# A change to a kernel

A Trainium2 kernel in raw Bass. Each change is traced through the code before it is run; then its result is given, and at the end why.

## The inputs

From the reference program:

~~~python
kernel_name = 'mk_flamingo_gated_d1_seqx_r4_a57a69'
~~~

The reference program's inputs, by name, type and shape:

~~~text
x: float32 [1, 2048, 256]
ctx_1024: float32 [1, 1601, 256]
mask_1x1xSxS2_bk0: bool [1, 1, 2048, 1601]
g_xattn: float32 [1]
g_ffn: float32 [1]
L0_xattn_Wq: float32 [256, 1024]
L0_xattn_Wk: float32 [256, 1024]
L0_xattn_Wv: float32 [256, 1024]
L0_xattn_Wo: float32 [1024, 256]
L0_ffn_Wg: float32 [8, 256]
L0_ffn_W1: float32 [8, 512, 256]
L0_ffn_W2: float32 [8, 512, 256]
L0_ffn_W3: float32 [8, 256, 512]
~~~

## The kernel

This version passes the check below. Parts that the changes do not touch are left out, as marked.

~~~python
from contextlib import ExitStack
import concourse.bass as bass
from concourse import mybir
F32 = mybir.dt.float32
BF16 = mybir.dt.bfloat16
I32 = mybir.dt.int32
U8 = mybir.dt.uint8
ALU = mybir.AluOpType
ACT = mybir.ActivationFunctionType
AX = mybir.AxisListType
P = 128
S = 2048
SK = 1601
D = 256
H = 16
HD = 64
KT = D // P
NT = S // P
HP = H // 2
GT = 4
GQ = GT * P
NR = NT // GT
CHUNKS = NR * HP
DUOS = CHUNKS * GT
NB = 4
BK = 400
LASTK = SK - (NB - 1) * BK
LAST0 = (NB - 1) * BK
LASTP = 404
NS = 4
STRIP = 101
SKP = LAST0 + LASTP
VW = HD + 1
BLOCKS = 13
PW = BLOCKS * 32
REGROUP = 16
TAIL = LASTK - (NS - 1) * P
RING_P = 8
MASKED = float(2.0 ** 125)
EPS = 1e-5
NE = 8
FH = 512
HT = FH // P
REGION = S + P
FULL = 2 * S // P
NG = FULL + NE - 1
NSCHED = NG
NOWHERE = NE * REGION
W_COL, ID_COL, XW = D, D + 1, D + 2
RSQRT_BITS = float(0x5f3759df)
RING = 8
N1 = 2 * RING
PHASES = ((0, RING), (RING, N1), (N1, NG))
EW = 3 * KT * FH
CN = GT + 1
MASK_DMAS = 4
MT = NT // MASK_DMAS
ROUTE0 = HP * GT + 15
LAST_STAGE = 29
BESIDE = ((0, 1, 2, 3), (4, 5, 6, 7), (8, 9, 10), (12, 13, 14), (15, 16), (17, 18, 19, 20, 21), (22, 23), (24, 25), (26, 27), (28, 29))
SCHED_TILES = {2: (1, range(0, 12)), 3: (1, range(12, 24)), 7: (2, range(0, 11)), 8: (2, range(11, 22))}
SCHED_STEP = 103
LAST_DUO = DUOS - GT
PRE = 6
K_STEPS = {0: 2, 6: 3, 7: 4, 8: 5, 10: 6, 12: 7}
BURST = 24
QUERIES_T = HP
XN_STEP = 20
LAST_WO = DUOS + 10
STEPS_FAST = DUOS + 12
def block_of(b):
    last = b == NB - 1
    return b * BK, LASTK if last else BK, STRIP if last else BK // NS
def build(nc, x, ctxT, mask, g_xattn, g_ffn, Wq, Wk, Wv, Wo, WgT, W1T, W2T, W3T, out):
    with ExitStack() as ctx:
        def sb(name, shape, dt, scope=ctx):
            return scope.enter_context(nc.sbuf_tensor(name, shape, dt))
        def psum(name):
            return ctx.enter_context(nc.psum_tensor(name, [P, 512], F32))
        def sem(name):
            return ctx.enter_context(nc.semaphore(name))
# ... lines 82 to 84 left out
        before = sb("before", [P, P], F32)
# ... lines 86 to 113 left out
        place_f = sb("place_f", [P, GT, NE], F32)
        place = sb("place", [P, 2, GT], I32)
        with ExitStack() as filling:
            xn_late = sb("xn_late", [P, NT - GT, D], F32, filling)
        rows = sb("rows", [P, 2, GT, XW], F32)
        rowsT = sb("rowsT", [P, GT, KT, P], F32)
        wo_sb = sb("wo_sb", [P, HP, D], F32)
        base = sb("base", [1, NE], F32)
        total = sb("total", [1, NE], F32)
        has_tile = sb("has_tile", [1, NE, NT], F32)
        in_all = sb("in_all", [1, NE], F32)
        used = sb("used", [1, NE], F32)
        used_rows = sb("used_rows", [1, NE], F32)
        sums = sb("sums", [1, 3, NE], F32)
        leap = sb("leap", [1, NE], F32)
        sched_f = sb("sched_f", [1, 2, NSCHED - N1, NE], F32)
        sched_s = sb("sched_s", [1, 2, NSCHED - N1], F32)
        n_tiles = sb("n_tiles", [1, 2], I32)
        sched = sb("sched", [1, 2, NSCHED], I32)
        pad_row = sb("pad_row", [1, NE], I32)
        with ExitStack() as attn:
            xnT = sb("xnT", [P, KT, S], F32, attn)
            wq_sb = sb("wq_sb", [P, KT, H * HD], F32, attn)
            with ExitStack() as fast:
                biases = sb("biases", [P, NT, LASTK], BF16, fast)
                kT = sb("kT", [P, HP, LASTK], F32, fast)
                qT = sb("qT", [P, 2, GQ], F32, fast)
                v_sb = sb("v_sb", [P, NS, H, HD], F32, fast)
                with ExitStack() as early:
                    mask8 = sb("mask8", [P, NT, SKP], U8, early)
                probsT = sb("probsT", [P, 2, NS, 4, 2, P], F32, fast)
                blocksT = sb("blocksT", [P, 2, BLOCKS, 2, P], F32, fast)
                ctx_last = sb("ctx_last", [P, KT, LASTP], F32, fast)
# ... lines 147 to 181 left out
            yg = sb("yg", [P, 3, D], F32, ffn)
# ... lines 183 to 222 left out
        rowsT_ps, rowsT_ready = sem("rowsT_ps"), sem("rowsT_ready")
        logits_ps, logits_ready = sem("logits_ps"), sem("logits_ready")
        gap_ready, exp_gap_ready, denom_ready, weigher_ready = (
            sem("gap_ready"), sem("exp_gap_ready"), sem("denom_ready"), sem("weigher_ready"))
        both_ready, counts_ps, counts_ready = sem("both_ready"), sem("counts_ps"), sem("counts_ready")
        chosen_step, routed, route = sem("chosen_step"), sem("routed"), sem("route")
        sched_ready, pads_made, pad_rows_ready = sem("sched_ready"), sem("pads_made"), sem("pad_rows_ready")
        scattered, padded = sem("scattered"), sem("padded")
        expert_in = [sem(f"expert{e}_in") for e in range(NE)]
        experts_ready = sem("experts_ready")
        xg_in = [sem(f"xg{n}_in") for n in range(RING)]
        xgT_ready = sem("xgT_ready")
        h1_ps, h2_ps, silu_ready, gated_ready = sem("h1_ps"), sem("h2_ps"), sem("silu_ready"), sem("gated_ready")
        gatedT_ps, gatedT_ready = sem("gatedT_ps"), sem("gatedT_ready")
        y_ps, y_ready = sem("y_ps"), sem("y_ready")
        ids_ready, added = sem("ids_ready"), sem("added")
        wg_in = sem("wg_in")
        x_regrouped = nc.dram_tensor("x_regrouped", (NOWHERE + P, XW), F32, kind="Internal").ap()
        block = ctx.enter_context(nc.Block())
        def beside(n):
            return BESIDE[n] if n < len(BESIDE) else ()
        def first(n, count):
            return isinstance(n, int) and n < count
        def write_pads(eng, e0, e1):
            eng.wait_ge(pads_made, 2)
            eng.wait_ge(pad_rows_ready, 1)
            for e in range(e0, e1):
                row = eng.value_load(pad_row[0:1, e:e + 1], min_val=0, max_val=(NE - 1) * REGION + S)
                eng.dma_start(x_regrouped[bass.ds(row, P), :], pads[:, :]).then_inc(padded, 16)
        def load_expert(eng, e):
            for n, w, k in ((0, W1T, KT), (1, W2T, KT), (2, W3T, HT)):
                eng.dma_start(w_sb[:, e, n * KT * FH:(n + 1) * KT * FH].rearrange("p (k n) -> p k n", k=k),
                              w[e].rearrange("(k p) n -> p k n", p=P)).then_inc(expert_in[e], 16)
        def tiles_there(eng):
            eng.wait_ge(sched_ready, 7)
            return eng.value_load(n_tiles[0:1, 0:1], min_val=FULL, max_val=NG)
        def last_tile(eng):
            return eng.value_load(n_tiles[0:1, 1:2], min_val=FULL - 1, max_val=NG - 1)
        def table(eng, row, s, top_value):
            return eng.value_load(sched[0:1, row, bass.ds(s, 1)], min_val=0, max_val=top_value)
        def scores_bank(u):
            return ps_s[u % 4] if u < 2 * BURST else (ps_s + ps_t)[(u - 2 * BURST) % 5]
# ... lines 265 to 285 left out
        def q_bank(c):
            return ps_a if c < QUERIES_T else ps_t[1]
        def wo_bank(g, half):
            return ps_s[2 + half] if g == CHUNKS // 2 - 1 else ps_a
        def half_bank(r, half):
            return ps_s[2] if isinstance(r, int) and r == NR - 1 and half == 1 else ps_a
        def last_block_only(eng):
            eng.wait_ge(flag_ready, 1)
            return eng.value_load(plainflag[0:1, 0:1], min_val=0, max_val=1) == 1
        def group_of(n):
            r = (n - ROUTE0) // (HP * GT)
            s = (n - ROUTE0) % (HP * GT)
            return (r, s) if 0 <= r < NR - 1 and s <= LAST_STAGE else (None, None)
        def counts_bank(r):
            return ps_o if isinstance(r, int) and r == NR - 2 else ps_a
        def turned_banks(d):
            return ((ps_s[3], ps_t[1]), (ps_t[0], ps_s[0]), (ps_s[1], ps_s[2]), (ps_s[3], ps_t[1]))[d - LAST_DUO]
        def pv_bank(c):
            return ps_s[0] if c == CHUNKS - 1 else ps_o
        def regroup(eng, c, g, b):
            strips = len(range(g, BLOCKS, 4))
            eng.dma_start(probsT[32 * g:32 * g + 32, c % 2, 0:strips, b, :, :],
                          blocksT[32 * b:32 * b + 32, c % 2, g::4, :, :]).then_inc(probsT_in[c % 2], 16)
        CTX_WK = 16 * 2
        LAST_STRIP = (NS - 1) * P
        SCHED_OPS = 24
        ENGINES = 4
        CONSTS = 10
        @block.sync
        def _(sp):
            def load_x(g):
                sp.dma_start(xs[:, GT * g:GT * g + GT, :], x[g * GQ:(g + 1) * GQ, :].rearrange("(t p) d -> p t d", p=P))\
                  .then_inc(x_in[g], 16)
            def load_half(w_tile, w, half, done):
                c0, c1 = half * H * HD // 2, (half + 1) * H * HD // 2
                sp.dma_start(w_tile[:, :, c0:c1], w[:, c0:c1].rearrange("(k p) n -> p k n", p=P)).then_inc(done, 16)
            def load_mask(c):
                sp.dma_start(mask8[:, c * MT:(c + 1) * MT, 0:SK], mask[c * MT * P:(c + 1) * MT * P, :]
                             .rearrange("(t p) k -> p t k", p=P)).then_inc(mask_in[c], 16)
# ... lines 325 to 341 left out
            def store(g):
                sp.wait_ge(group_added, g + 1)
                sp.dma_start(out[g * GQ:(g + 1) * GQ, :].rearrange("(t p) d -> p t d", p=P),
                             xs[:, GT * g:GT * g + GT, :]).then_inc(stored[g], 16)
            def expert_there(e):
                sp.wait_ge(expert_in[e], 48)
                sp.nop().then_inc(experts_ready, 1)
            def load_tile(i, k):
                s = RING * i + k
                if not first(s, RING):
                    sp.wait_ge(y_ready, s - RING + 2)
                row = table(sp, 0, s, NOWHERE)
                tile = x_regrouped[bass.ds(row, P), :]
                for q in range(4):
                    sp.dma_start(xg_blocks[32 * q:32 * q + 32, k % RING, :, :],
                                 tile[:, q * D // 4:(q + 1) * D // 4].rearrange("(b j) n -> j b n", j=32))\
                      .then_inc(xg_in[k % RING], 16)
                sp.dma_start(xw[:, bass.ds(s, 1), :].squeeze(1), tile[:, D:]).then_inc(xg_in[k % RING], 16)
# ... lines 360 to 422 left out
                    sp.dma_start(g_mask8[:, :], mask[bass.ts(i, P), :]).then_inc(g_mask_in, 16)
                sp.wait_ge(attention_done, ENGINES)
                for g in range(NR - 1):
                    store(g)
                for e in range(NE):
                    load_expert(sp, e)
                    expert_there(e)
                sp.wait_ge(sched_ready, 2)
                sp.wait_ge(scattered, 16 * 2 * GT * (NR - 1))
                for k in range(RING):
                    load_tile(0, k)
                later_tiles()
            there = tiles_there(sp)
            for n in range(NR + 1):
                sp.wait_ge(stored[n], 16)
            sp.wait_ge(added, 16 * FULL)
            for s in range(FULL, NG):
                sp.wait_ge(xg_in[s % RING], 16 * 5 * (s // RING + 1))
                with sp.If(there > s):
                    sp.wait_ge(added, 16 * (s + 1))
        @block.gpsimd
        def _(pool):
            pool.memset(mask8[:, :, SKP - 4:], 0).then_inc(mask_pad, 1)
            pool.memset(ident[:, :], 0.0).then_inc(const_ready, 1)
            pool.wait_ge(const_ready, 1)
            pool.affine_select(out=ident[:, :], in_=ident[:, :], compare_op=ALU.not_equal, fill=1.0, base=0,
                               pattern=[[-1, P]], channel_multiplier=1).then_inc(const_ready, 1)
            pool.memset(probs[:, :, LASTK:], 0.0).then_inc(pads_set, 1)
            pool.memset(v_sb[:, NS - 1, :, :], 0.0).then_inc(pads_ready, 1)
            pool.memset(both[:, 0:GT, :], 0.0).then_inc(pads_ready, 1)
            pool.memset(used[:, :], 0.0).then_inc(pads_ready, 1)
            pool.memset(used_rows[:, :], 0.0).then_inc(pads_ready, 1)
            pool.memset(ones[:, :], 1.0).then_inc(const_ready, 1)
            pool.memset(pads[:, :], 0.0).then_inc(pads_made, 1)
            pool.memset(before[:, :], 1.0).then_inc(const_ready, 1)
# ... lines 458 to 465 left out
            def mask_biases(c):
                pool.wait_ge(mask_in[c], 16)
                pool.tensor_scalar(biases[:, c * MT:(c + 1) * MT, :], mask8[:, c * MT:(c + 1) * MT, LAST0:SK],
                                   -MASKED, MASKED, ALU.mult, ALU.add).then_inc(biases_ready, 1)
            pool.wait_ge(pads_made, 1)
            pool.wait_ge(const_ready, CONSTS)
            pool.tensor_copy(pads[:, ID_COL:], row_no[:, NT:]).then_inc(pads_made, 1)
            pool.tensor_scalar(taken[:, :], number[:, :], float(REGION), None, ALU.mult).then_inc(pads_made, 1)
            pool.wait_ge(pads_made, 3)
            STEPS = 12
            def routing(r, s):
                def step(ins, n):
                    ins.then_inc(pool_step, 1)
                    pool.wait_ge(pool_step, STEPS * r + n)
                    if not isinstance(r, int):
                        pool.sem_inc(carried, 1)
                def per_tile(v):
                    return v.unsqueeze(1).to_broadcast([P, GT, NE])
# ... lines 484 to 511 left out
                for n in range(each * (s - 22), each * (s - 21)):
                    if 0 <= n < 2 * GT:
                        t, c = divmod(n, 2)
                        pool.indirect_dma_start(out=x_regrouped,
                                                out_offset=bass.IndirectOffsetOnAxis(ap=place[:, c, t:t + 1], axis=0),
                                                in_=rows[:, c, t, :], in_offset=None).then_inc(scattered, 16)
            def scale(d):
                pool.wait_ge(inv_ready, d + 1)
                u = 2 * d % RING_P
                duo = probs[:, u:u + 2, 0:LASTK]
                pool.tensor_tensor(duo, duo, inv_sum[:, u:u + 2].unsqueeze(2).to_broadcast([P, 2, LASTK]), ALU.mult)\
                    .then_inc(scaled, 1)
            def step_of(n):
# ... lines 525 to 533 left out
                r, s = group_of(n)
                if r is not None:
                    routing(r, s)
            for n in range(PRE):
                step_of(n)
            def fast_attention():
                for n in range(PRE, STEPS_FAST):
                    step_of(n)
                pool.wait_ge(scaled, DUOS)
            def full_attention():
                settled(pool)
                pool.memset(g_ctxT[:, :, SK:], 0.0).then_inc(g_pads, 1)
                pool.memset(g_v[:, :, :, HD:], 1.0).then_inc(g_pads, 1)
                pool.memset(g_probs[:, :, SK:], 0.0).then_inc(g_pads, 1)
                pool.wait_ge(g_pads, 3)
                pool.nop().then_inc(attention_done, 1)
                with pool.Fori(0, NR - 1) as r:
                    for s in range(LAST_STAGE + 1):
                        routing(r, s)
                    pool.wait_ge(scattered, 16 * 2 * GT * r + 16 * 2 * GT)
                    pool.sem_inc(rows_free, 1)
            def experts():
                def add_rows(s, slot, buf):
                    pool.wait_ge(y_ready, s + 2)
                    pool.wait_ge(ids_ready, s + 1)
                    if not first(s, 1):
                        pool.wait_ge(added, 16 * s)
                    if not isinstance(s, int):
                        pool.sem_inc(carried, 1)
                    pool.indirect_dma_start(out=out, out_offset=bass.IndirectOffsetOnAxis(ap=ids[:, slot:slot + 1], axis=0),
                                            in_=yg[:, buf, :], in_offset=None, compute_op=ALU.add).then_inc(added, 16)
                def add_tile(i, k):
                    add_rows(RING * i + k, k, k % 2)
                for n in range(NR - 1):
                    pool.wait_ge(stored[n], 16)
                for n in range(N1):
                    for s in beside(n):
                        routing(NR - 1, s)
                    add_tile(n // RING, n % RING)
                for n in (NR - 1, NR):
                    pool.wait_ge(stored[n], 16)
                with pool.Fori(N1 // RING, FULL // RING - 1) as i:
                    for k in range(RING):
                        add_tile(i, k)
                for s in range(FULL - RING, FULL - 1):
                    add_tile(s // RING, s % RING)
                there = tiles_there(pool)
                for s in range(FULL, NG):
                    with pool.If(there > s):
                        add_tile((s - 1) // RING, (s - 1) % RING)
                add_rows(last_tile(pool), RING, 2)
            with pool.If(last_block_only(pool)):
                fast_attention()
                experts()
            with pool.Else():
                full_attention()
                experts()
        @block.scalar
        def _(act):
            def gates_tanh():
                act.wait_ge(g_in, 32)
                act.activation(tanh_g[:, :], gates[:, :], ACT.Tanh).then_inc(tanh_ready, 1)
            def keys(p):
                act.wait_ge(k_ps, p + 1)
                act.mul(kT[:, p, :], (ps_s[p] if p < 2 else ps_t[p % 2])[:, 0:LASTK], -1.0).then_inc(k_ready, 1)
            def queries(c):
                act.wait_ge(q_ps, c + 1)
                act.copy(qT[:, c % 2, :], q_bank(c)[:, :]).then_inc(q_ready, 1)
            def move_xnT(c):
                act.wait_ge(xnT_ps, c + 1)
                act.copy(xnT[:, c % 2, c // 2 * GQ:(c // 2 + 1) * GQ], ps_t[c % 2][:, :]).then_inc(xnT_ready, 1)
            def mask_words(c):
                act.wait_ge(mask_in[c], 16)
                if c >= 1:
                    act.wait_ge(words_seen, c)
                words = mask8[:, c * MT:(c + 1) * MT, :].bitcast(I32)
                act.activation(blocksT[:, 1, 0:5, :, :].rearrange("p c u n -> p (c u n)")[:, 0:MT * LAST0 // 4]
                               .rearrange("p (t n) -> p t n", t=MT), words[:, :, 0:LAST0 // 4], ACT.Copy,
                               accum_out=word_max[:, 0, c:c + 1]).then_inc(words_seen, 1)
# ... lines 613 to 627 left out
            def exps(d):
                for u in (2 * d, 2 * d + 1):
                    b = u % RING_P
                    act.wait_ge(masked_ready, u + 1)
                    act.activation(probs[:, b, 0:LASTK], probs[:, b, 0:LASTK], ACT.Exp, bias=neg_max[:, b:b + 1],
                                   scale=-1.0, accum_out=sum_exp[:, b:b + 1]).then_inc(probs_ready, 1)
            def values(c):
                s, half = c // 2, c % 2
                w = TAIL if s == NS - 1 else P
                act.wait_ge(pads_ready, 2)
                act.wait_ge(v_ps, c + 1)
                act.copy(v_sb[0:w, s, 8 * half:8 * half + 8, :],
                         ps_o[0:w, :].rearrange("p (h d) -> p h d", h=8)).then_inc(v_ready, 1)
            def outputs(c):
                act.wait_ge(pv_ready, c + 1)
                if c >= 4:
                    act.wait_ge(wo_ps, 2 * ((c - 4) // 2) + 2)
                act.copy(oT[:, c % 4, :].rearrange("p (t b n) -> p t b n", t=GT, b=4),
                         pv_bank(c)[:, :].rearrange("p (b t n) -> p t b n", b=4, t=GT)).then_inc(oT_ready, 1)
            def move_turned(d):
                act.wait_ge(turned_ps, d - LAST_DUO + 1)
                bank, c, t = turned_banks(d)[1], CHUNKS - 1, d % GT
                act.copy(probsT[:, c % 2, 0:NS - 1, :, 1, 32 * t:32 * t + 32],
                         bank[:, 0:LAST_STRIP].rearrange("p (s b j) -> p s b j", s=NS - 1, b=4)).then_inc(turned[1], 1)
                act.copy(probsT[0:32, c % 2, NS - 1, :, 1, 32 * t:32 * t + 32],
                         bank[0:32, LAST_STRIP:].rearrange("p (b j) -> p b j", b=4)).then_inc(turned[1], 1)
# ... lines 654 to 697 left out
            def fast_attention():
                for n in range(PRE, STEPS_FAST):
                    step_of(n)
                act.wait_ge(probs_ready, 2 * DUOS)
                act.wait_ge(oT_ready, CHUNKS)
# ... lines 703 to 743 left out
            def experts():
                def silu_of(s):
                    act.wait_ge(h1_ps, s + 1)
                    if not (isinstance(s, int) and s == 0):
                        act.wait_ge(gated_ready, s)
                    act.activation(silu[:, :], ps_s[0][:, :], ACT.Silu).then_inc(silu_ready, 1)
                def copy_gatedT(s):
                    act.wait_ge(gatedT_ps, s + 1)
                    if not (isinstance(s, int) and s == 0):
                        act.wait_ge(y_ps, s + 1)
                    act.copy(gatedT[:, :, :], ps_t[0][:, :].rearrange("p (k n) -> p k n", k=HT)).then_inc(gatedT_ready, 1)
                def ffn_tile(i, k):
                    s = RING * i + k
                    copy_gatedT(s)
                    silu_of(s + 1)
                act.sem_inc(gatedT_ready, 1)
                silu_of(0)
                for n in range(N1):
                    for s in beside(n):
                        routing(NR - 1, s)
                    ffn_tile(n // RING, n % RING)
                with act.Fori(N1 // RING, FULL // RING - 1) as i:
                    for k in range(RING):
                        ffn_tile(i, k)
                for s in range(FULL - RING, FULL - 1):
                    ffn_tile(s // RING, s % RING)
                there = tiles_there(act)
                for s in range(FULL, NG):
                    with act.If(there > s):
                        ffn_tile((s - 1) // RING, (s - 1) % RING)
                copy_gatedT(last_tile(act))
# ... lines 775 to 781 left out
        def _(dve):
            def rsqrt(n, inv, t, a, values, counter, done):
                if n > 0:
                    dve.wait_ge(counter, done + n)
                if n == 0:
                    ins = dve.tensor_scalar(t, values, EPS, None, ALU.add)
# ... lines 788 to 796 left out
            def statistics(t0, t1):
                for t in range(t0, t1):
                    dve.wait_ge(x_in[t // GT], 16)
                    dve.bn_stats(halves[:, t, :], xs[:, t, :]).then_inc(ln_stat, 1)
            def mean_and_rsqrt(t0, t1, done):
                dve.wait_ge(ln_stat, t0 + t1)
                for t in range(t0, t1):
                    dve.bn_aggr(mean_var[:, t, :], halves[:, t, :]).then_inc(ln_stat, 1)
                dve.wait_ge(ln_stat, 2 * t1)
                for n in range(11):
                    rsqrt(n, stat[:, 0, t0:t1], stat[:, 1, t0:t1], stat[:, 2, t0:t1], mean_var[:, t0:t1, 1], ln, done)
                dve.wait_ge(ln, done + 11)
            def normalise(t):
                row = xn[:, t, :] if t < GT else xn_late[:, t - GT, :]
                dve.tensor_scalar(row, xs[:, t, :], mean_var[:, t, 0:1], stat[:, 0, t:t + 1], ALU.subtract, ALU.mult)\
                   .then_inc(xn_ready, 1)
            def mask_words(c):
                dve.wait_ge(mask_in[c], 16)
                words = mask8[:, c * MT:(c + 1) * MT, :].bitcast(I32)
                dve.tensor_reduce(word_max[:, 1, c * MT:(c + 1) * MT], words[:, :, LAST0 // 4:], AX.X, ALU.max)\
                   .then_inc(mask_seen, 1)
# ... lines 818 to 822 left out
            def mask_flag():
                dve.wait_ge(mask_seen, MASK_DMAS)
                dve.wait_ge(words_seen, MASK_DMAS)
                dve.tensor_reduce(rowflag[:, 0:1], word_max[:, 0, 0:MASK_DMAS], AX.X, ALU.max).then_inc(flag_step, 1)
                dve.tensor_reduce(rowflag[:, 1:2], word_max[:, 1, :], AX.X, ALU.min).then_inc(flag_step, 1)
                dve.wait_ge(flag_step, 2)
                dve.tensor_scalar(rowflag[:, 2:3], rowflag[:, 0:1], 0.0, None, ALU.is_equal).then_inc(flag_step, 1)
                dve.tensor_scalar(rowflag[:, 3:4], rowflag[:, 1:2], 0.0, None, ALU.is_gt).then_inc(flag_step, 1)
                dve.wait_ge(flag_step, 4)
                dve.tensor_tensor(rowflag[:, 0:1], rowflag[:, 2:3], rowflag[:, 3:4], ALU.mult).then_inc(flag_step, 1)
            def flag_everywhere():
                dve.wait_ge(flag_sum, 1)
                dve.tensor_scalar(plainflag[:, :], ps_t[1][0:1, 0:1], float(P), None, ALU.is_equal).then_inc(flag_ready, 1)
            def choose_experts(r, n):
                def spread(v):
                    return v.unsqueeze(2).to_broadcast([P, GT, NE])
# ... lines 839 to 858 left out
            def routing(r, s):
# ... lines 860 to 877 left out
                if s in (6, 7):
# ... lines 879 to 886 left out
                    for t in (2 * s - 12, 2 * s - 11):
                        row = rows[:, 0, t, 0:D].rearrange("p (q h i) -> p h q i", q=4, h=KT)
                        dve.tensor_scalar(row, xs[:, bass.ds(GT * r + t, 1), :].squeeze(1).rearrange("p (h q i) -> p h q i", h=KT, q=4),
                                          r_mean_var[:, t, 0:1], var[:, 0, t:t + 1], ALU.subtract, ALU.mult)\
                           .then_inc(rows_ready, 1)
                if 13 <= s < 16:
                    for n in range(4 * (s - 13), min(4 * (s - 12), 11)):
                        choose_experts(r, n)
                if s == 16:
                    dve.wait_ge(chosen_step, 11 * r + 11)
                    if isinstance(r, int) and r == 0:
                        dve.wait_ge(pads_ready, 2)
                    dve.tensor_tensor(both[:, GT:, :], chosen[:, 0, :, :], chosen[:, 1, :, :], ALU.add).then_inc(both_ready, 1)
                    dve.tensor_tensor(gap[:, 0, :], top[:, 1, :], top[:, 0, :], ALU.subtract).then_inc(gap_ready, 1)
                    dve.wait_ge(both_ready, 3 * r + 1)
                    dve.tensor_tensor(pairs[:, 0:2 * GT - 1, :], both[:, 0:2 * GT - 1, :], both[:, 1:, :], ALU.add).then_inc(both_ready, 1)
                    dve.wait_ge(both_ready, 3 * r + 2)
                    if not isinstance(r, int):
                        dve.sem_inc(carried, 1)
                    dve.tensor_tensor(counts[:, :, :], pairs[:, 0:CN, :], pairs[:, 2:2 + CN, :], ALU.add).then_inc(both_ready, 1)
                if s == 18:
                    dve.wait_ge(exp_gap_ready, r + 1)
                    dve.tensor_scalar(gap[:, 2, :], gap[:, 1, :], 1.0, None, ALU.add).then_inc(denom_ready, 1)
                if s == 19:
                    dve.wait_ge(denom_ready, r + 1)
                    dve.reciprocal(gap[:, 2, :], gap[:, 2, :]).then_inc(weigher_ready, 1)
            def schedule(phase, ops):
                last = phase == len(PHASES) - 1
                s0, s1 = PHASES[phase]
                count = 22 if last else SCHED_OPS
                turns = turn[0:1, 0:s1 - s0]
                past, leaps = sched_f[:, 0, 0:s1 - s0, :], sched_f[:, 1, 0:s1 - s0, :]
                experts_of, rows_of = sched_s[:, 1, 0:s1 - s0], sched_s[:, 0, 0:s1 - s0]
                ends, here = sums[:, 0, :], sums[:, 2, :]
                for n in ops:
                    if n > 0:
                        dve.wait_ge(route, SCHED_OPS * phase + n)
                    if n == 0:
                        ins = dve.tensor_scalar(base[:, :], number[0:1, :], float(REGION), None, ALU.mult)
                    if n == 1:
                        ins = dve.tensor_tensor(total[:, :], taken[0:1, :], base[:, :], ALU.subtract)
                    if n == 2:
                        ins = dve.scalar_tensor_tensor(out=has_tile[:, :, :], in0=total[:, :].unsqueeze(2).to_broadcast([1, NE, NT]),
                                                       scalar=0.0 if last else -float(P),
                                                       in1=fill[0:1, :].unsqueeze(1).to_broadcast([1, NE, NT]),
                                                       op0=ALU.add, op1=ALU.is_gt if last else ALU.is_ge)
                    if n == 3:
                        ins = dve.tensor_reduce(in_all[:, :], has_tile[:, :, :], AX.X, ALU.add)
                    if n == 4:
                        ins = dve.tensor_tensor(sums[:, 0, :], in_all[:, :], used[:, :], ALU.subtract)
                    if 5 <= n < 11:
                        shift = 1 << (n - 5) // 2
                        a, b = sums[:, (n - 5) // 2, :], sums[:, ((n - 5) // 2 + 1) % 3, :]
                        ins = dve.tensor_copy(b[:, 0:shift], a[:, 0:shift]) if n % 2 else \
                            dve.tensor_tensor(b[:, shift:], a[:, shift:], a[:, 0:NE - shift], ALU.add)
                    if n == 11:
                        ins = dve.tensor_scalar(leap[:, :], in_all[:, :], -float(P), float(REGION), ALU.mult, ALU.add)
                    if n == 12:
                        ins = dve.tensor_tensor(leap[:, 0:NE - 1], leap[:, 0:NE - 1], used_rows[:, 1:], ALU.add)
                    if n == 13:
                        ins = dve.tensor_tensor(past, turns.unsqueeze(2).to_broadcast([1, s1 - s0, NE]),
                                                ends.unsqueeze(1).to_broadcast([1, s1 - s0, NE]), ALU.is_ge)
                    if n == 14:
                        ins = dve.tensor_tensor(leaps, past, leap[:, :].unsqueeze(1).to_broadcast([1, s1 - s0, NE]), ALU.mult)
                    if n == 15:
                        ins = dve.tensor_reduce(experts_of, past, AX.X, ALU.add)
                    if n == 16:
                        ins = dve.tensor_reduce(rows_of, leaps, AX.X, ALU.add)
                    if n == 17:
                        ins = dve.scalar_tensor_tensor(out=rows_of, in0=turns, scalar=float(P), in1=rows_of,
                                                       op0=ALU.mult, op1=ALU.add)
                    if n == 18:
                        ins = dve.tensor_tensor(rows_of, rows_of, used_rows[:, 0:1].to_broadcast([1, s1 - s0]), ALU.add)
                    if n == 19:
                        ins = dve.tensor_scalar(n_tiles[:, 0:1], ends[:, NE - 1:], float(N1), None, ALU.add) if last else \
                            dve.tensor_scalar(sums[:, 1, :], ends, float(s1 - s0), None, ALU.min)
                    if n == 20:
                        ins = dve.tensor_scalar(n_tiles[:, 1:2], ends[:, NE - 1:], float(N1 - 1), None, ALU.add) if last else \
                            dve.tensor_copy(here[:, 0:1], sums[:, 1, 0:1])
                    if n == 21:
                        ins = dve.tensor_copy(pad_row[:, :], taken[0:1, :]) if last else \
                            dve.tensor_tensor(here[:, 1:], sums[:, 1, 1:], sums[:, 1, 0:NE - 1], ALU.subtract)
                    if n == 22:
                        ins = dve.tensor_tensor(used[:, :], used[:, :], here, ALU.add)
                    if n == 23:
                        ins = dve.tensor_scalar(used_rows[:, :], used[:, :], float(P), None, ALU.mult)
                    ins.then_inc(route, 1)
                if count - 1 in ops:
                    dve.wait_ge(route, SCHED_OPS * phase + count)
                    dve.tensor_scalar(sched[:, 1, s0:s1], experts_of, float(NE - 1), None, ALU.min).then_inc(sched_ready, 1)
                    dve.tensor_scalar(sched[:, 0, s0:s1], rows_of, float(NOWHERE), None, ALU.min).then_inc(sched_ready, 1)
                    if last:
                        dve.sem_inc(sched_ready, 1)
                        dve.sem_inc(pad_rows_ready, 1)
            def inverses(d):
                b = 2 * d % RING_P
                dve.wait_ge(probs_ready, 2 * d + 2)
                dve.reciprocal(inv_sum[:, b:b + 2], sum_exp[:, b:b + 2]).then_inc(inv_ready, 1)
            def mask_and_max(d):
                tile = GT * (d // (HP * GT)) + d % GT
                if d % (HP * GT) == 0:
                    dve.wait_ge(biases_ready, d // (HP * GT) + 1)
                for u in (2 * d, 2 * d + 1):
                    b = u % RING_P
                    dve.wait_ge(scores_ready, u + 1)
                    if u >= RING_P:
                        dve.wait_ge(blocks_ready, (u - RING_P) // 2 + 1)
                    dve.tensor_tensor_reduce(probs[:, b, 0:LASTK], scores_bank(u)[:, 0:LASTK], biases[:, tile, :],
                                             HD ** -0.5, 3e38, ALU.add, ALU.min, neg_max[:, b:b + 1])\
                       .then_inc(masked_ready, 1)
            def transpose_blocks(d):
                c, t, u = d // GT, d % GT, 2 * d % RING_P
                if t == 0 and c >= 2:
                    dve.wait_ge(probsT_in[c % 2], 16 * REGROUP * (c // 2))
                if d < 2:
                    dve.wait_ge(pads_set, 1)
                dve.wait_ge(scaled, d + 1)
                dve.transpose(blocksT[:, c % 2, :, :, t * 32:(t + 1) * 32].rearrange("p c u n -> p u c n"),
                              probs[:, u:u + 2, :].rearrange("p u (c n) -> p u c n", n=32)).then_inc(blocks_ready, 1)
            def transpose_x(i, k):
                dve.wait_ge(xg_in[k % RING], 16 * 5 * (i + k // RING + 1))
                dve.transpose(xgT[:, k % 4, :, :].rearrange("p h (b j) -> p b h j", j=32),
                              xg_blocks[:, k % RING, :, :].rearrange("p b (h i) -> p b h i", i=32)).then_inc(xgT_ready, 1)
            def move_turned(d):
                dve.wait_ge(turned_ps, d - LAST_DUO + 1)
                bank, c, t = turned_banks(d)[0], CHUNKS - 1, d % GT
                dve.tensor_copy(probsT[:, c % 2, 0:NS - 1, :, 0, 32 * t:32 * t + 32],
                                bank[:, 0:LAST_STRIP].rearrange("p (s b j) -> p s b j", s=NS - 1, b=4)).then_inc(turned[0], 1)
                dve.tensor_copy(probsT[0:32, c % 2, NS - 1, :, 0, 32 * t:32 * t + 32],
                                bank[0:32, LAST_STRIP:].rearrange("p (b j) -> p b j", b=4)).then_inc(turned[0], 1)
            def residual(g, half):
                t0 = GT * (g // 4) + 2 * half
                dve.wait_ge(wo_ps, 2 * g + half + 1)
                if g == CHUNKS // 2 - 1:
                    dve.wait_ge(x2_ready, 2 * g + half - 1)
                two = xs[:, t0:t0 + 2, :]
                dve.scalar_tensor_tensor(out=two, in0=wo_bank(g, half)[:, :].rearrange("p (t d) -> p t d", t=2),
                                         scalar=tanh_g[:, 0:1], in1=two, op0=ALU.mult, op1=ALU.add)\
                   .then_inc(x2_ready, 1)
                if g % 4 == 3 and half == 1:
                    dve.wait_ge(x2_ready, 2 * g + 2)
                    dve.sem_inc(group_added, 1)
# ... lines 1029 to 1074 left out
            def fast_attention():
                for n in range(PRE, STEPS_FAST):
                    step_of(n)
            def full_attention():
# ... lines 1079 to 1087 left out
                with dve.Fori(0, NT) as i:
# ... lines 1089 to 1094 left out
                    with dve.Fori(0, HP) as pair:
# ... lines 1096 to 1108 left out
                        for odd in range(2):
                            dve.tensor_reduce(g_min[:, odd, 4:5], g_min[:, odd, 0:NB], AX.X, ALU.min).then_inc(g_min_ready, 1)
                        for odd in range(2):
                            dve.wait_ge(g_pv_block, 2 * NB * n + NB * odd + NB + 1)
                            dve.reciprocal(g_min[:, odd, 5:6], ps_o[:, HD:VW]).then_inc(g_inv_ready, 1)
                            dve.wait_ge(g_inv_ready, 2 * n + odd + 1)
                            dve.tensor_scalar(o_rows[:, bass.ds(pair * P + odd * HD, HD)], ps_o[:, 0:HD],
                                              g_min[:, odd, 5:6], None, ALU.mult).then_inc(g_o_ready, 1)
                    dve.wait_ge(g_wo_ps, i + 1)
                    dve.scalar_tensor_tensor(out=xs[:, i, :], in0=ps_s[2][:, 0:D], scalar=tanh_g[:, 0:1],
                                             in1=xs[:, i, :], op0=ALU.mult, op1=ALU.add).then_inc(g_x2_ready, 1)
                dve.wait_ge(g_x2_ready, NT + 1)
                dve.sem_inc(group_added, NR)
# ... lines 1122 to 1130 left out
            def experts():
                def gate(s):
                    dve.wait_ge(silu_ready, s + 1)
                    dve.wait_ge(h2_ps, s + 1)
                    if not (isinstance(s, int) and s == 0):
                        dve.wait_ge(gatedT_ps, s)
                    dve.tensor_tensor(gated[:, :], ps_s[1][:, :], silu[:, :], ALU.mult).then_inc(gated_ready, 1)
                def weigh(s, slot, buf):
                    if not first(s, RING) and slot < RING:
                        dve.wait_ge(added, 16 * (s - RING + 1))
                    mine = xw[:, bass.ds(s, 1), :].squeeze(1)
                    dve.tensor_copy(ids[:, slot:slot + 1], mine[:, ID_COL - D:]).then_inc(ids_ready, 1)
                    dve.wait_ge(y_ps, s + 2)
                    if not first(s, 2) and buf < 2:
                        dve.wait_ge(added, 16 * (s - 1))
                    dve.tensor_scalar(yg[:, buf, :], ps_o[:, 0:D], mine[:, W_COL - D:W_COL - D + 1], None, ALU.mult)\
                       .then_inc(y_ready, 1)
                def ffn_tile(i, k):
                    s = RING * i + k
                    gate(s + 1)
                    weigh(s, k % RING, k % 2)
                    if not (isinstance(s, int) and s + 3 >= NG):
                        transpose_x(i, k + 3)
                dve.sem_inc(y_ready, 1)
                transpose_x(0, 2)
                gate(0)
                for n in range(N1):
                    for s in beside(n):
                        routing(NR - 1, s)
                    if n in SCHED_TILES:
                        phase, ops = SCHED_TILES[n]
                        dve.wait_ge(routed, NR - 2 + phase)
                        schedule(phase, ops)
                    ffn_tile(n // RING, n % RING)
                with dve.Fori(N1 // RING, FULL // RING - 1) as i:
                    for k in range(RING):
                        ffn_tile(i, k)
                for s in range(FULL - RING, FULL - 1):
                    ffn_tile(s // RING, s % RING)
                there = tiles_there(dve)
                for s in range(FULL, NG):
                    with dve.If(there > s):
                        ffn_tile((s - 1) // RING, (s - 1) % RING)
                weigh(last_tile(dve), RING, 2)
# ... lines 1175 to 1181 left out
        def _(pe):
            pe.wait_ge(const_ready, CONSTS)
            pe.wait_ge(kv_in, CTX_WK)
            def keys(p):
                if p >= 4:
                    pe.wait_ge(k_ready, p - 1)
                for k in range(KT):
                    mm = pe.matmul((ps_s[p] if p < 2 else ps_t[p % 2])[:, 0:LASTK], wk_sb[:, k, p * P:(p + 1) * P],
                                   ctx_last[:, k, 0:LASTK], start=(k == 0), stop=(k == KT - 1))
                mm.then_inc(k_ps, 1)
            def queries(c):
                i, p = c // HP, c % HP
                for k in range(KT):
                    mm = pe.matmul(q_bank(c)[:, :], wq_sb[:, k, p * P:(p + 1) * P], xnT[:, k, i * GQ:(i + 1) * GQ],
                                   start=(k == 0), stop=(k == KT - 1))
                mm.then_inc(q_ps, 1)
            def transpose_xn(c):
                k, t0 = c % 2, GT * (c // 2)
                pe.wait_ge(xn_ready, t0 + GT)
                if c >= 2:
                    pe.wait_ge(xnT_ready, c - 1)
                for t in range(GT):
                    tile = xn[:, t, :] if c < 2 else xn_late[:, t0 - GT + t, :]
                    mm = pe.transpose(ps_t[c % 2][:, t * P:(t + 1) * P], tile[:, k * P:(k + 1) * P], ident[:, :])
                mm.then_inc(xnT_ps, 1)
# ... lines 1207 to 1236 left out
            def scores(d):
                c, t = d // GT, d % GT
                if t == 0:
                    pe.wait_ge(q_ready, c + 1)
                    if c < HP:
                        pe.wait_ge(k_ready, max(2, c + 1))
                if d == BURST + 2:
                    pe.wait_ge(xnT_ready, 2 * NR)
# ... lines 1245 to 1253 left out
            def values(c):
                s, half = c // 2, c % 2
                w = TAIL if s == NS - 1 else P
                if c == 0:
                    pe.wait_ge(wv_in, 16)
                else:
                    pe.wait_ge(v_ready, c)
                for k in range(KT):
                    mm = pe.matmul(ps_o[0:w, :], ctx_last[:, k, s * P:s * P + w],
                                   wv_sb[:, k, half * 512:(half + 1) * 512], start=(k == 0), stop=(k == KT - 1))
                mm.then_inc(v_ps, 1)
# ... lines 1265 to 1297 left out
            def out_projection(g, half):
                pe.wait_ge(oT_ready, 2 * g + 2)
                for n in range(2):
                    t = 2 * half + n
                    for c in (2 * g, 2 * g + 1):
                        mm = pe.matmul(wo_bank(g, half)[:, n * D:(n + 1) * D], oT[:, c % 4, t * P:(t + 1) * P], wo_sb[:, c % HP, :],
                                       start=(c == 2 * g), stop=(c == 2 * g + 1))
                mm.then_inc(wo_ps, 1)
            def halves_before(n):
                return max(0, min(CHUNKS, (n - 15) // 4))
# ... lines 1308 to 1379 left out
            def fast_attention():
                for n in range(PRE, STEPS_FAST):
                    step_of(n)
                pe.wait_ge(x2_ready, CHUNKS - 2)
# ... lines 1384 to 1461 left out
            def experts():
                def hidden(s, buf, expert, n, bank, done):
                    for k in range(KT):
                        mm = pe.matmul(bank[:, :], xgT[:, buf, k, :],
                                       w_sb[:, bass.ds(expert, 1), (n * KT + k) * FH:(n * KT + k + 1) * FH].squeeze(1),
                                       start=(k == 0), stop=(k == KT - 1))
                    mm.then_inc(done, 1)
                def first_hidden(s, buf, expert):
                    pe.wait_ge(xgT_ready, s + 1)
                    pe.wait_ge(experts_ready, expert + 1)
                    if not (isinstance(s, int) and s == 0):
                        pe.wait_ge(silu_ready, s)
                    hidden(s, buf, expert, 0, ps_s[0], h1_ps)
                def second_hidden(s, buf, expert):
                    if not (isinstance(s, int) and s == 0):
                        pe.wait_ge(gated_ready, s)
                    hidden(s, buf, expert, 1, ps_s[1], h2_ps)
                def transpose_gated(s):
                    pe.wait_ge(gated_ready, s + 1)
                    pe.wait_ge(gatedT_ready, s + 1)
                    for k in range(HT):
                        mm = pe.transpose(ps_t[0][:, k * P:(k + 1) * P], gated[:, k * P:(k + 1) * P], ident[:, :])
                    mm.then_inc(gatedT_ps, 1)
                def project_down(s, expert):
                    pe.wait_ge(gatedT_ready, s + 2)
                    pe.wait_ge(y_ready, s + 1)
                    for k in range(HT):
                        mm = pe.matmul(ps_o[:, 0:D], gatedT[:, k, :], w_sb[:, bass.ds(expert, 1), 2 * KT * FH + k * D:2 * KT * FH + (k + 1) * D].squeeze(1), start=(k == 0), stop=(k == HT - 1))
                    mm.then_inc(y_ps, 1)
# ... lines 1491 to 1495 left out
                def ffn_tile(i, k):
                    s = RING * i + k
                    ahead = table(pe, 1, s + 1, NE - 1)
                    first_hidden(s + 1, (k + 1) % 4, ahead)
                    transpose_gated(s)
                    second_hidden(s + 1, (k + 1) % 4, ahead)
                    now = table(pe, 1, s, NE - 1)
                    project_down(s, now)
# ... lines 1504 to 1530 left out
_INS = ["x", "ctx_1024", "mask_1x1xSxS2_bk0", "g_xattn", "g_ffn", "L0_xattn_Wq", "L0_xattn_Wk", "L0_xattn_Wv",
        "L0_xattn_Wo", "L0_ffn_Wg", "L0_ffn_W1", "L0_ffn_W2", "L0_ffn_W3"]
def kernel(**inputs):
# ... lines 1534 to 1554 left out
    for name, v in laid_out.items():
        v = np.ascontiguousarray(v)
        arrays[name + "_dram"] = v
        args.append(nc.dram_tensor(name + "_dram", v.shape, mybir.dt.from_np(v.dtype), kind="ExternalInput").ap())
    args.append(nc.dram_tensor("out_dram", (S + P, D), F32, kind="ExternalOutput").ap())
# ... lines 1560 to 1563 left out
~~~

## The check

Each version is built for the chip and then run in the instruction-level simulator with its race detector on. The run must end, and the outputs must be finite and agree with the reference within bounds. A version can fail by a data race, a semaphore race, a deadlock, NaN or inf, wrong values, a read of memory that it has not written, or a refusal by the build. The simulator fills memory that was never written with NaN and refuses most reads of bytes that still belong to an earlier tile.

## Change 1, to the kernel above

~~~diff
--- before.py
+++ after.py
@@ -58,7 +58,7 @@
 ROUTE0 = HP * GT + 15
 LAST_STAGE = 29
 BESIDE = ((0, 1, 2, 3), (4, 5, 6, 7), (8, 9, 10), (12, 13, 14), (15, 16), (17, 18, 19, 20, 21), (22, 23), (24, 25), (26, 27), (28, 29))
-SCHED_TILES = {2: (1, range(0, 12)), 3: (1, range(12, 24)), 7: (2, range(0, 11)), 8: (2, range(11, 22))}
+SCHED_TILES = {2: (1, range(0, 12)), 3: (1, range(12, 24)), 7: (2, range(0, 11)), 8: (2, range(11, 26))}
 SCHED_STEP = 103
 LAST_DUO = DUOS - GT
 PRE = 6
@@ -128,7 +128,7 @@
         leap = sb("leap", [1, NE], F32)
         sched_f = sb("sched_f", [1, 2, NSCHED - N1, NE], F32)
         sched_s = sb("sched_s", [1, 2, NSCHED - N1], F32)
-        n_tiles = sb("n_tiles", [1, 2], I32)
+        n_tiles = sb("n_tiles", [1, 3], I32)
         sched = sb("sched", [1, 2, NSCHED], I32)
         pad_row = sb("pad_row", [1, NE], I32)
         with ExitStack() as attn:
@@ -235,7 +235,7 @@
         h1_ps, h2_ps, silu_ready, gated_ready = sem("h1_ps"), sem("h2_ps"), sem("silu_ready"), sem("gated_ready")
         gatedT_ps, gatedT_ready = sem("gatedT_ps"), sem("gatedT_ready")
         y_ps, y_ready = sem("y_ps"), sem("y_ready")
-        ids_ready, added = sem("ids_ready"), sem("added")
+        ids_ready, added, last_added = sem("ids_ready"), sem("added"), sem("last_added")
         wg_in = sem("wg_in")
         x_regrouped = nc.dram_tensor("x_regrouped", (NOWHERE + P, XW), F32, kind="Internal").ap()
         block = ctx.enter_context(nc.Block())
@@ -435,11 +435,12 @@
             there = tiles_there(sp)
             for n in range(NR + 1):
                 sp.wait_ge(stored[n], 16)
-            sp.wait_ge(added, 16 * FULL)
+            sp.wait_ge(added, 16 * (FULL - 1))
             for s in range(FULL, NG):
                 sp.wait_ge(xg_in[s % RING], 16 * 5 * (s // RING + 1))
                 with sp.If(there > s):
-                    sp.wait_ge(added, 16 * (s + 1))
+                    sp.wait_ge(added, 16 * s)
+            sp.wait_ge(last_added, 16)
         @block.gpsimd
         def _(pool):
             pool.memset(mask8[:, :, SKP - 4:], 0).then_inc(mask_pad, 1)
@@ -553,15 +554,17 @@
                     pool.wait_ge(scattered, 16 * 2 * GT * r + 16 * 2 * GT)
                     pool.sem_inc(rows_free, 1)
             def experts():
-                def add_rows(s, slot, buf):
+                def add_rows(s, slot, buf, ahead=None, done=added):
                     pool.wait_ge(y_ready, s + 2)
                     pool.wait_ge(ids_ready, s + 1)
-                    if not first(s, 1):
+                    if ahead is not None:
+                        pool.wait_ge(added, ahead)
+                    elif not first(s, 1):
                         pool.wait_ge(added, 16 * s)
                     if not isinstance(s, int):
                         pool.sem_inc(carried, 1)
                     pool.indirect_dma_start(out=out, out_offset=bass.IndirectOffsetOnAxis(ap=ids[:, slot:slot + 1], axis=0),
-                                            in_=yg[:, buf, :], in_offset=None, compute_op=ALU.add).then_inc(added, 16)
+                                            in_=yg[:, buf, :], in_offset=None, compute_op=ALU.add).then_inc(done, 16)
                 def add_tile(i, k):
                     add_rows(RING * i + k, k, k % 2)
                 for n in range(NR - 1):
@@ -581,7 +584,8 @@
                 for s in range(FULL, NG):
                     with pool.If(there > s):
                         add_tile((s - 1) // RING, (s - 1) % RING)
-                add_rows(last_tile(pool), RING, 2)
+                ahead = pool.value_load(n_tiles[0:1, 2:3], min_val=16 * (FULL - 2), max_val=16 * (NG - 1))
+                add_rows(last_tile(pool), RING, 2, ahead, last_added)
             with pool.If(last_block_only(pool)):
                 fast_attention()
                 experts()
@@ -913,7 +917,7 @@
             def schedule(phase, ops):
                 last = phase == len(PHASES) - 1
                 s0, s1 = PHASES[phase]
-                count = 22 if last else SCHED_OPS
+                count = 26 if last else SCHED_OPS
                 turns = turn[0:1, 0:s1 - s0]
                 past, leaps = sched_f[:, 0, 0:s1 - s0, :], sched_f[:, 1, 0:s1 - s0, :]
                 experts_of, rows_of = sched_s[:, 1, 0:s1 - s0], sched_s[:, 0, 0:s1 - s0]
@@ -967,9 +971,16 @@
                         ins = dve.tensor_copy(pad_row[:, :], taken[0:1, :]) if last else \
                             dve.tensor_tensor(here[:, 1:], sums[:, 1, 1:], sums[:, 1, 0:NE - 1], ALU.subtract)
                     if n == 22:
-                        ins = dve.tensor_tensor(used[:, :], used[:, :], here, ALU.add)
+                        ins = dve.tensor_scalar(sums[:, 1, :], ends, ends[:, NE - 1:], -1.0, ALU.subtract, ALU.is_equal) \
+                            if last else dve.tensor_tensor(used[:, :], used[:, :], here, ALU.add)
                     if n == 23:
-                        ins = dve.tensor_scalar(used_rows[:, :], used[:, :], float(P), None, ALU.mult)
+                        ins = dve.tensor_reduce(sums[:, 2, 0:1], sums[:, 1, :], AX.X, ALU.max) if last else \
+                            dve.tensor_scalar(used_rows[:, :], used[:, :], float(P), None, ALU.mult)
+                    if n == 24:
+                        ins = dve.scalar_tensor_tensor(out=sums[:, 2, 1:2], in0=ends[:, NE - 1:], scalar=float(N1 - 2),
+                                                       in1=sums[:, 2, 0:1], op0=ALU.add, op1=ALU.add)
+                    if n == 25:
+                        ins = dve.tensor_scalar(n_tiles[:, 2:3], sums[:, 2, 1:2], 16.0, None, ALU.mult)
                     ins.then_inc(route, 1)
                 if count - 1 in ops:
                     dve.wait_ge(route, SCHED_OPS * phase + count)
~~~

### Trace

1. The hunks, in order.
   - `SCHED_TILES` tile 8: phase 2 runs ops 11..25 instead of 11..21.
   - `n_tiles`: [1, 2] becomes [1, 3], 4 more bytes on a partition.
   - One new semaphore, `last_added`.
   - `sync` tail: waits on `added` drop by one tile, and a wait on `last_added` for 16 is new.
   - `add_rows`: new arguments `ahead` and `done`. The wait before the add and the semaphore it raises can be replaced.
   - Pool, last add: loads `n_tiles[0:1, 2:3]`, waits for that much of `added`, raises `last_added`.
   - `schedule`: `count` is 26 in the last phase. Ops 22 and 23 get last-phase forms, and ops 24 and 25 are new. They write `sums[:, 1, :]`, `sums[:, 2, 0:2]` and `n_tiles[:, 2:3]`, and raise the semaphore `route`.

2. Constants. FULL = 2*2048/128 = 32 and NE = 8, so NG = 39. N1 = 16. `there` lies in 32..39, and the last tile has index `there - 1`.

3. Does the longer op list keep the counts of `route`? Phase 2 waits for `SCHED_OPS * phase + n` = 48 + n. Op 22 waits for 70, op 25 for 73, and the closing wait is 48 + 26 = 74. Phases 0 and 1 give 24 each, and phase 2 now gives 26. Tile 7 runs ops 0..10 and tile 8 runs 11..25, so `count - 1 in ops` asks whether 25 is in range(11, 26), which holds once. `sched_ready` still gets three increments in phase 2, reaching 7 as `tiles_there` expects. The part of `step_of` that runs phase 0 is left out, but `count` there is unchanged.

4. Do the new ops overwrite something live? The scan copies 0 to 1, 1 to 2 and 2 to 0 over ops 5..10, so `ends = sums[:, 0, :]` is the result, and the other two rows are last read at ops 8 and 10. In the last phase ops 19 to 21 write only `n_tiles` and `pad_row`, and `here` is not used. So op 22 into `sums[:, 1, :]` and ops 23 and 24 into `sums[:, 2, ...]` use dead rows. Each op waits for the one before through `route`, which matters because the Trainium skill (VectorE) says program order alone does not protect a same-engine read after write. Every read of 23, 24 and 25 has such a wait.

5. Are the operands legal? Op 22 has a [1, 1] fp32 pointer scalar `ends[:, NE - 1:]` and an immediate -1.0, all on partition 0. Op 23 reduces [1, 8] to [1, 1] by max in fp32. Op 24 has [1, 1] inputs in SBUF starting in one quadrant. Op 25 writes fp32 to I32, the same conversion as ops 19 and 20. The numbers are small whole numbers, exact in fp32.

6. What value results? `ends[e]` is the running count of phase-2 tiles, and `ends[7] = there - 16`. Op 22 marks every e with `ends[e] - ends[7] == -1`. Op 23 gives q = 1 if such an e exists. Op 24 gives `there - 16 + 14 + q` = `there - 2 + q`, and op 25 multiplies by 16.
   With `there` = 32 and q = 0 the value is 480 = 16*(FULL - 2), the stated minimum. With `there` = 39 and q = 1 it is 608 = 16*38, the stated maximum. Experts at the end with no tile left have a difference of 0, so they do not disturb q.

7. Is `n_tiles[2]` written before Pool loads it? Op 25 raises `route` to 74, DVE waits for 74, and only after that issues the `sem_inc` that takes `sched_ready` to 7. Pool calls `tiles_there(pool)` first, which waits for 7. The load follows. It closes.

8. Which tiles raise `added` now? Pool's static loop gives tiles 0..15, `Fori(2, 3)` gives 16..23, the static loop to `FULL - 1` gives 24..30, and the `If` bodies give 31..`there - 2`. That is `there - 1` tiles. For `there` = 32 the total is 16*31, which matches `16 * (FULL - 1)` in `sync`. For `there` = 34, `sync` enters s = 32 and 33 and last waits for 16*33, the total. No wait exceeds the total, and `last_added` reaches 16 once.

9. Do DVE's waits still end? `weigh` waits for `16 * (s - RING + 1)` and `16 * (s - 1)` for s up to `there - 2`. The last `weigh` has slot 8 and buf 2, so it skips both. None needs the increment that moved away. `load_tile` waits on `y_ready`, not `added`. The body of `later_tiles` is left out.

10. What orders the last add against the others? Tile `there - 2` is issued after Pool has seen `added >= 16*(there - 2)`, so tiles 0..`there - 3` have landed. With q = 1 the last add waits for 16*(there - 1), as before. With q = 0 it waits for 16*(there - 2), already met, so the last two accumulates can be in flight together. The Trainium skill (DMA) says an accumulate beside another access of the same bytes can lose an addition. Do the two touch the same rows of `out`?

11. With q = 0, no boundary of `ends` lies at total - 1, so the last tile and the one before belong to one expert. Both are phase-2 tiles, since `there - 2` is at least 30 against N1 = 16, and phase 2 places an expert's remaining tiles consecutively: op 17 adds 128 per turn, while the leap changes only at a boundary. The rows are therefore consecutive in that expert's region. A token is sent by `place[:, 0, t]` and `place[:, 1, t]` to its two choices. If these are distinct experts, one expert holds a token once; `choose_experts` is partly left out. Real rows are then disjoint.

12. What of the pad rows? Every pad tile carries ids from `row_no[:, NT:]`, so two tiles with pads could name the same rows past S. Of an expert's tiles only its last is partly filled: `has_tile` with `is_gt` 0 counts a tile once it starts below `total`, so an earlier one is full. Tile `there - 2`, followed by a tile of the same expert, has no pads. When the preceding tile is another expert's last, q = 1 and the full wait is kept. Rows are 256 fp32 = 1024 bytes, with no sharing of bytes between rows.

13. Could overlapping accumulates confuse a semaphore? The skill warns that two DMAs in flight on one semaphore can satisfy an intermediate count early. Here tile `there - 2` raises `added` and the last raises `last_added`, so no wait mixes them. The relaxed wait is met before tile `there - 2` is issued, so it has only one way to be met.

14. Buffers of the two adds: `ids` slot 8 and `yg` buffer 2 against a slot 0..7 and buffer 0 or 1. No sharing. `out` itself is complete when the kernel ends: `sync` waits for all of `added` and then for `last_added`.

15. Could the race check object to two unordered indirect writes as such? `routing` on Pool issues scatters to `x_regrouped` in a loop with no wait between them, which shows indirect writes to distinct rows of one tensor being unordered in a version that passes. That evidence is for plain writes, so a small doubt remains for accumulates.

16. Weighing. No fault was found in counts, operands, bounds or liveness. The riskiest new access is the last accumulate into `out` beside that of tile `there - 2`. It is closed by op 22's `ALU.subtract, ALU.is_equal`, which restores the full wait when the two tiles belong to different experts, and otherwise leaves distinct rows. The forecast is a pass, with a race report on `out` as the remaining risk.

Verdict before the run: it passes the check (chance of passing: 84 in 100).

### Result

The version passed the check. It also gave the right result on a Trainium2 chip.

## Why change 1 passed

A near version failed with a semaphore race:

~~~text
SemaphoreRace: Pool (I-4169) increments semaphore 237:added from 560 to 576 and is not ordered after SP (I-3318)'s wait for it >= 560, which can be met by Pool (I-4108) (incremented it to 560) and also by this update: on hardware the wait may pass after either.
~~~

From that version to this one:

~~~diff
--- before.py
+++ after.py
@@ -236,5 +236,5 @@
         gatedT_ps, gatedT_ready = sem("gatedT_ps"), sem("gatedT_ready")
         y_ps, y_ready = sem("y_ps"), sem("y_ready")
-        ids_ready, added = sem("ids_ready"), sem("added")
+        ids_ready, added, last_added = sem("ids_ready"), sem("added"), sem("last_added")
         wg_in = sem("wg_in")
         x_regrouped = nc.dram_tensor("x_regrouped", (NOWHERE + P, XW), F32, kind="Internal").ap()
@@ -436,9 +436,10 @@
             for n in range(NR + 1):
                 sp.wait_ge(stored[n], 16)
-            sp.wait_ge(added, 16 * FULL)
+            sp.wait_ge(added, 16 * (FULL - 1))
             for s in range(FULL, NG):
                 sp.wait_ge(xg_in[s % RING], 16 * 5 * (s // RING + 1))
                 with sp.If(there > s):
-                    sp.wait_ge(added, 16 * (s + 1))
+                    sp.wait_ge(added, 16 * s)
+            sp.wait_ge(last_added, 16)
         @block.gpsimd
         def _(pool):
@@ -554,5 +555,5 @@
                     pool.sem_inc(rows_free, 1)
             def experts():
-                def add_rows(s, slot, buf, ahead=None):
+                def add_rows(s, slot, buf, ahead=None, done=added):
                     pool.wait_ge(y_ready, s + 2)
                     pool.wait_ge(ids_ready, s + 1)
@@ -564,5 +565,5 @@
                         pool.sem_inc(carried, 1)
                     pool.indirect_dma_start(out=out, out_offset=bass.IndirectOffsetOnAxis(ap=ids[:, slot:slot + 1], axis=0),
-                                            in_=yg[:, buf, :], in_offset=None, compute_op=ALU.add).then_inc(added, 16)
+                                            in_=yg[:, buf, :], in_offset=None, compute_op=ALU.add).then_inc(done, 16)
                 def add_tile(i, k):
                     add_rows(RING * i + k, k, k % 2)
@@ -585,5 +586,5 @@
                         add_tile((s - 1) // RING, (s - 1) % RING)
                 ahead = pool.value_load(n_tiles[0:1, 2:3], min_val=16 * (FULL - 2), max_val=16 * (NG - 1))
-                add_rows(last_tile(pool), RING, 2, ahead)
+                add_rows(last_tile(pool), RING, 2, ahead, last_added)
             with pool.If(last_block_only(pool)):
                 fast_attention()
~~~

The version holds because the last accumulate no longer raises `added`. When op 22 finds no boundary one tile before the end, the loaded `ahead` is 16*(`there` - 2). The last add is then issued while tile `there` - 2 may still be in flight, so two accumulates can run together.

In the near version both raised `added`. Its message shows the result: SP's wait for `added` >= 560 can be met by Pool's increment to 560 and also by the increment from 560 to 576. 560 is 16*35, so with the old `sp.wait_ge(added, 16 * (s + 1))` the wait is likely the one at s = 34, and 576 = 16*36 would make `there` 36.

The rule is the message's: a wait must not be open to an unordered second increment. The DMA page of the Trainium skill gives the same ground, that two DMAs in flight sharing one semaphore can fill each other's count.

Here `.then_inc(done, 16)` with `last_added` splits them. SP waits for the `there` - 1 tiles on `added`, then `sp.wait_ge(last_added, 16)`. The kernel before the change needed no split, since each add first waited for `added` >= 16*s.

The data side rests on the two tiles naming different rows: one expert's consecutive tiles, the earlier one full.

The trace in hindsight. The forecast was right. Step 13 decided it: separate semaphores for the two accumulates that may overlap; steps 6, 8 and 10 supply the counts, and recount correctly (31 tiles and 480 for `there` = 32; 608 as maximum).

Step 13's phrase "The relaxed wait is met before tile `there - 2` is issued" holds, since `add_tile` waits for 16*(`there` - 2) before issuing that tile.

Step 11 rested on the left-out part of `choose_experts` for two distinct choices per token. Step 15's doubt about unordered accumulates is settled for this run by the pass; which value of q the run took is likely 0, since the near version's last increment was unordered.

To carry over. When a wait between two DMAs is relaxed so that both may be in flight, check that they raise different semaphores, or that any increment a wait on the shared one leaves out is ordered after that wait or after the increments it counts, and that every waiter's threshold is recounted for each one, besides checking that their destination rows differ.
